# A change to a kernel

A Trainium2 kernel in raw Bass. Each change is traced through the code before it is run; then its result is given, and at the end why.

## The inputs

The reference program's inputs, by name, type and shape:

~~~text
x: float32 [4, 256, 128, 128]
L0_conv_conv1_w: float32 [256, 256]
L0_conv_bn1_s: float32 [256]
L0_conv_bn1_b: float32 [256]
L0_conv_q_w: float32 [32, 256]
L0_conv_q_b: float32 [32]
L0_conv_k_w: float32 [32, 256]
L0_conv_k_b: float32 [32]
L0_conv_v_w: float32 [256, 256]
L0_conv_v_b: float32 [256]
L0_conv_att_gamma: float32 []
L0_conv_bn2_s: float32 [256]
L0_conv_bn2_b: float32 [256]
L0_conv_conv2_w: float32 [256, 256]
L0_conv_bn3_s: float32 [256]
L0_conv_bn3_b: float32 [256]
~~~

## The kernel

This version passes the check below. Parts that the changes do not touch are left out, as marked.

~~~python
import concourse.bass as bass
from concourse import mybir
from contextlib import ExitStack
F32 = mybir.dt.float32
F16 = mybir.dt.float16
I32 = mybir.dt.int32
ACT = mybir.ActivationFunctionType
ALU = mybir.AluOpType
AX = mybir.AxisListType
B, C, H, D = 4, 256, 128, 32
S = H // 2
N = S * S
P = 128
CH = C // P
IB = 512
NB = N // IB
IT = IB // P
JT = N // P
JC = N // IB
EU = IT * JC
PU = EU // 2
JP = JC // 2
LOWEST = -3.0e38
BR = IB // S
UR = 8
DR = 8
PIECES = 4
VB = 2
VU = JT // VB
LOG_P = 8.0
SHIFT = 256.0
V_TOP = 2.0 ** 14
BN = 1.0 / (1.0 + 1e-5) ** 0.5
DN, DV, UP = 6, 5, 5
V_OF = (3, 2, 3, 2, 2, 2, 2, 2)
def attention_block_kernel(nc, x, w1, s1, b1, wq, bq, wk, bk, wv, bv, gamma, s2, b2, w2, s3, b3,
                           ident_d, down_w, up_w, out):
    with ExitStack() as ctx:
        def sb(name, shape, dt=F32):
            return ctx.enter_context(nc.sbuf_tensor(name, shape, dt))
        def bank(name):
            return ctx.enter_context(nc.psum_tensor(name, [P, 512], F32))
        def sem(name):
            return ctx.enter_context(nc.semaphore(name))
        xr = sb("xr", [P, NB, CH, BR, S])
        a = sb("a", [P, CH, N])
        ks = sb("ks", [P, N], F16)
        qs = sb("qs", [P, N], F16)
        qm = sb("qm", [3 * D, IB], F16)
        kd = sb("kd", [3 * D, JP * IB], F16)
        k_even = sb("k_even", [2 * D, IB])
        k_diff = sb("k_diff", [2 * D, IB])
        above = sb("above", [P, 2, IB])
        vh = sb("vh", [P, JT, C + 2], F16)
        vl = sb("vl", [P, JT, C], F16)
        ph = sb("ph", [P, 4, IB], F16)
        pl = sb("pl", [P, 4, IB], F16)
        osb = sb("osb", [P, IT, C])
        hbuf = sb("hbuf", [P, CH, IB])
        win = sb("win", [P, 2, CH, BR + 2, S])
        xres = sb("xres", [P, 4, UR, H])
        xin = sb("xin", [P, 2, DR, H])
        rd = sb("rd", [P, UR // 2 + 1, S])
        rt = sb("rt", [P, UR // 2, 2, S])
        y2 = sb("y2", [P, UR, S])
        cd = sb("cd", [P, UR, S + 1])
        ct = sb("ct", [P, UR, S, 2])
        dd = sb("dd", [P, DR // 2, S])
        w1t = sb("w1t", [P, CH, C])
        wvt = sb("wvt", [P, CH, C])
        w2t = sb("w2t", [P, CH, C])
        wva = sb("wva", [P, CH, C])
        wqk = sb("wqk", [P, CH, 4 * D])
        ident = sb("ident", [P, P])
        ident_h = sb("ident_h", [P, P], F16)
        dw = sb("dw", [P, S])
        uw = sb("uw", [P, S, 2])
        par = sb("par", [P, 8, CH])
        S1, B1, S2, B2, S3, B3, BV = range(7)
        gam = sb("gam", [P, 1])
        qkb = sb("qkb", [P, 1])
        mx = sb("mx", [P, IT, JC])
# ... lines 83 to 108 left out
        c1_rdy, c1_done = sem("c1_rdy"), sem("c1_done")
        qk_rdy, qk_hi, qk_done = sem("qk_rdy"), sem("qk_hi"), sem("qk_done")
        v_rdy, vh_rdy, v_done, vscale = sem("v_rdy"), sem("vh_rdy"), sem("v_done"), sem("vscale")
        amax_part, amax_rdy, bound_row, bound_one, bound_all = (
            sem(n) for n in ("amax_part", "amax_rdy", "bound_row", "bound_one", "bound_all"))
        qm_rdy, emx_rdy, emx_free, m_link, mt_rdy, m_rdy = (
            sem(n) for n in ("qm_rdy", "emx_rdy", "emx_free", "m_link", "mt_rdy", "m_rdy"))
        kd_step, kd_rdy, above_in, above_rdy = sem("kd_step"), sem("kd_rdy"), sem("above_in"), sem("above_rdy")
        et_rdy, p_rdy, pl_rdy, pv_done = sem("et_rdy"), sem("p_rdy"), sem("pl_rdy"), sem("pv_done")
        acc_rdy, rl_rdy, acc_out, acc_out_v = sem("acc_rdy"), sem("rl_rdy"), sem("acc_out"), sem("acc_out_v")
        ot_rdy, ot_done, h_rdy = sem("ot_rdy"), sem("ot_done"), sem("h_rdy")
        cv_rdy, y_rdy = sem("cv_rdy"), sem("y_rdy")
        late_v = sem("late_v")
        def at_least(eng, s, value):
            if isinstance(value, int) and value <= 0:
                return
            eng.wait_ge(s, value)
        def walk(enter, block, leave):
            for b in range(B):
                enter(b)
                for n in range(NB):
                    block(b, n, n)
                leave(b)
        def held(eng, value):
            return value if isinstance(value, int) else eng.snap(value)
        def is_first(b):
            return isinstance(b, int) and b == 0
        def is_last(b, c):
            return isinstance(b, int) and b == B - 1 and c == NB - 1
        def maxima_before(b, n):
            return b * (EU + PU * (NB - 1)) + (EU + (n - 1) * PU if not (isinstance(n, int) and n == 0) else 0)
        def pairs_before(b, n):
            return b * (PU * (NB - 1)) + (n - 1) * PU
        def first_maxima(b, i):
            return ((emx, et[0])[i % 2], i - 1) if is_first(b) else ((emx, *et)[i % 3], i - 2)
        def weighted(i):
            return (wrk, et[1])[i % 2][:, :].rearrange("p (r c) -> p r c", c=H)
        def up_pieces(b, n, c):
            for j in range(PIECES):
                back = 3 if j < 3 else 2
                g = b * NB + n
                if isinstance(g, int) and g < back:
                    continue
                wrap = c < back
                yield (j, g * PIECES - 11 + j, b - 1 if wrap else b, n + NB - back if wrap else n - back,
                       (c - back) % 2, (1 + j) % PIECES)
            if is_last(b, c):
                for j in range(PIECES, PIECES + MORE_LAST):
                    yield j, (NB * B - 1) * PIECES - 11 + j, b, n - 2, (n - 2) % 2, (1 + j) % PIECES
        def late_piece(u):
            chunk = u // PIECES
            return (u + 3) % 4, B - 1, chunk - (B - 1) * NB, chunk % 2, u % PIECES
        def xslot(j):
            return (j + 1) % 4
        def piece_rows(n, k):
            return k % 2, (n * (2 * BR) + (k // 2) * UR)
        def dram_rows(t, b, half, row, rows):
            v = t[bass.ds(b, 1), half * P:(half + 1) * P, bass.ds(row, rows), :]
            return v.rearrange("o p r c -> (o p) r c")
        def v_before(ck):
            return sum(V_OF[:ck])
        def p_before(ck):
            return PIECES * ck - v_before(ck)
        V_ALL, P_ALL = v_before(NB), p_before(NB)
        XRES_FIRST = [(V_ALL - s + 3) // 4 for s in range(4)]
        assert P_ALL % 2 == 0
        def down_count(b, d):
            return (b - 1) * (DN * NB * PIECES) + DN * (P_ALL + d)
# ... lines 177 to 179 left out
        def _(sp):
            sp.dma_start(dw[:], down_w.partition_broadcast(P)).then_inc(dw_ld, 16)
            def load_weights():
                sp.dma_start(ident[:], ident_d).then_inc(wts_ld, 16)
                for dst, t in ((osb[:, 0:2, :], w1), (osb[:, 2:4, :], wv), (hbuf[:, :, 0:C], w2)):
                    sp.dma_start(dst, t.rearrange("(o p) c -> p o c", p=P)).then_inc(wts_ld, 16)
                sp.dma_start(hbuf[0:D, 0, C:2 * C], wk).then_inc(wts_ld, 16)
                sp.dma_start(hbuf[0:D, 1, C:2 * C], wq).then_inc(wts_ld, 16)
# ... lines 188 to 201 left out
            for d in (*FIRST_LOADS, *(d for d in range(NB * PIECES) if d not in FIRST_LOADS)):
# ... lines 203 to 207 left out
                if j < V_OF[ck]:
                    i = v_before(ck) + j
                    at_least(sp, down_v, DV * (i - 3))
                    sp.dma_start(xres[:, i % 4], src).then_inc(xres_ld[i % 4], 16)
                else:
                    i = p_before(ck) + j - V_OF[ck]
                    at_least(sp, down_p, DN * (i - 1))
                    sp.dma_start(xin[:, i % 2], src).then_inc(xin_ld[i % 2], 16)
            def load_shortcut(j, u, b, n, k):
                half, row = piece_rows(n, k)
                s = xslot(j)
                uses = (u - s) // 4 if isinstance(u, int) else None
                at_least(sp, stored[s], (u - s) * 4 if uses is None else uses * 16)
                if isinstance(u, int) and u < 4:
                    sp.wait_ge(down_v, DV * V_ALL)
                sp.dma_start(xres[:, s], dram_rows(x, b, half, row, UR)).then_inc(xres_ld[s], 16)
            def enter(b):
                pass
            def blk(b, n, c):
                ups = {j: (u, ub, un, k) for j, u, ub, un, _, k in up_pieces(b, n, c)}
                for j in range(PIECES):
                    if not (isinstance(b, int) and b == B - 1):
                        i = n * PIECES + j
                        sp.wait_ge(down_p, down_count(b + 1, i - 1))
                        sp.dma_start(xin[:, j % 2], dram_rows(x, b + 1, j % 2, (n * 2 + j // 2) * DR, DR)).then_inc(
                            xin_ld[j % 2], 16)
                    if j in ups:
                        load_shortcut(j, *ups[j])
                for j in range(PIECES, len(ups)):
                    load_shortcut(j, *ups[j])
            def leave(b):
                pass
# ... lines 240 to 245 left out
        def down_piece(eng, ops, s, count, src, tmp, dst, first_small_row):
            pair = src.rearrange("p (r two) c -> p r two c", two=2)
            even, odd = pair[:, :, 0, :], pair[:, :, 1, :]
            rw = dw[:, bass.ds(first_small_row, DR // 2)].unsqueeze(2).broadcast_to([P, DR // 2, H])
            cw = dw[:, :].unsqueeze(1).broadcast_to([P, DR // 2, S])
            cols = even.rearrange("p r (c two) -> p r c two", two=2)
            ops.tensor_tensor(odd, odd, even, ALU.subtract).then_inc(s, 1)
            eng.wait_ge(s, count + 1)
            ops.tensor_tensor(odd, odd, rw, ALU.mult).then_inc(s, 1)
            eng.wait_ge(s, count + 2)
            ops.tensor_tensor(even, even, odd, ALU.add).then_inc(s, 1)
            eng.wait_ge(s, count + 3)
            ops.tensor_tensor(tmp, cols[:, :, :, 1], cols[:, :, :, 0], ALU.subtract).then_inc(s, 1)
            eng.wait_ge(s, count + 4)
            ops.tensor_tensor(tmp, tmp, cw, ALU.mult).then_inc(s, 1)
            eng.wait_ge(s, count + 5)
            ops.tensor_tensor(dst, cols[:, :, :, 0], tmp, ALU.add).then_inc(s, 1)
        def up_chain(eng, ops, s, base, n, par_, k, buffers, added):
            rd_, rt_, y2_, cd_, ct_ = buffers
            half, q = k % 2, k // 2
            w = win[:, par_, half, q * (BR // 2):q * (BR // 2) + BR // 2 + 2, :]
            R = UR // 2
            ops.tensor_tensor(rd_, w[:, 1:R + 2, :], w[:, 0:R + 1, :], ALU.subtract).then_inc(s, 1)
            eng.wait_ge(s, base + 1)
            first = n * BR + q * R
            for parity in range(2):
                wt = uw[:, bass.ds(first, R), parity:parity + 1].broadcast_to([P, R, S])
                last = ops.tensor_tensor(rt_[:, :, parity, :], rd_[:, parity:parity + R, :], wt, ALU.mult)
            last.then_inc(s, 1)
            eng.wait_ge(s, base + 2)
            at_least(eng, up_v, added * 2)
            mid = w[:, 1:R + 1, :].unsqueeze(2).broadcast_to([P, R, 2, S])
            ops.tensor_tensor(y2_.rearrange("p (r two) c -> p r two c", two=2), mid, rt_, ALU.add).then_inc(s, 1)
            eng.wait_ge(s, base + 3)
            ops.tensor_tensor(cd_[:, :, 1:S], y2_[:, :, 1:S], y2_[:, :, 0:S - 1], ALU.subtract).then_inc(s, 1)
            eng.wait_ge(s, base + 4)
            at_least(eng, up_added, added * 2)
            for parity in range(2):
                wt = uw[:, :, parity].unsqueeze(1).broadcast_to([P, UR, S])
                last = ops.tensor_tensor(ct_[:, :, :, parity], cd_[:, :, parity:parity + S], wt, ALU.mult)
            last.then_inc(s, 1)
        @block.gpsimd
        def _(pool):
            ops = nc.gpsimd
            ops.memset(ks[3 * D:P, :], SHIFT).then_inc(mem_ok, 1)
            pool.wait_ge(mem_ok, 1)
            ops.memset(vh[:, :, C:C + 2], 1.0).then_inc(mem_ok, 1)
            pool.wait_ge(mem_ok, 2)
            ops.memset(ones[:], 1.0).then_inc(mem_ok, 1)
            pool.wait_ge(mem_ok, 3)
            ops.memset(cd[:], 0.0).then_inc(mem_ok, 1)
            pool.wait_ge(mem_ok, 4)
            ops.memset(ones_d[:], 1.0).then_inc(mem_ok, 1)
            pool.wait_ge(mem_ok, 5)
            pool.wait_ge(dw_ld, 16)
            for i, (ck, j) in enumerate((ck, j) for ck in range(NB) for j in range(V_OF[ck], PIECES)):
                pool.wait_ge(xin_ld[i % 2], 16 * (i // 2 + 1))
                small = (2 * ck + j // 2) * (DR // 2)
                down_piece(pool, ops, down_p, DN * i, xin[:, i % 2], dd[:],
                           xr[:, ck, j % 2, (j // 2) * (DR // 2):(j // 2 + 1) * (DR // 2), :], small)
            pool.wait_ge(par_ld, 16 * N_PAR)
            def up_piece(u, n, par_, k, base, added):
                up_chain(pool, ops, up_p, base, n, par_, k, (rd[:], rt[:], y2[:], cd[:], ct[:]), added)
            def enter(b):
                if not (isinstance(b, int) and b == B - 1):
                    pool.wait_ge(c1_rdy, b * (2 * NB) + 2 * NB)
            def blk(b, n, c):
                ups = {j: (u, un, pr, k) for j, u, _, un, pr, k in up_pieces(b, n, c)}
                g = b * NB + n
                for j in range(max(PIECES, len(ups))):
                    if j in ups:
                        if j == 3:
                            pool.wait_ge(y_rdy, g * 2)
                        u = ups[j][0]
                        up_piece(*ups[j], u * UP, u)
                    if not (isinstance(b, int) and b == B - 1):
                        i = n * PIECES + j
                        fills = P_ALL // 2
                        pool.wait_ge(xin_ld[j % 2], b * (16 * NB * PIECES // 2) + n * 32 + (16 * (fills + j // 2 + 1)))
                        small = (n * 2 + j // 2) * (DR // 2)
                        dst = xr[:, bass.ds(n, 1), j % 2, (j // 2) * (DR // 2):(j // 2 + 1) * (DR // 2), :]
                        down_piece(pool, ops, down_p, down_count(b + 1, i), xin[:, j % 2], dd[:],
                                   dst.rearrange("p o r c -> p (o r) c"), small)
            def leave(b):
                pass
            walk(enter, blk, leave)
            before = LATE
            for i, u in enumerate(LATE_POOL):
                _, _, un, pr, k = late_piece(u)
                if u == LATE_POOL_LAST_CHUNK:
                    pool.wait_ge(y_rdy, 2 * NB * B)
                up_piece(u, un, pr, k, (LATE + i) * UP, before)
                before = LATE + LATE_ORDER.index(u) + 1
        @block.scalar
        def _(act):
            ops = nc.scalar
            def weights_of(s, t):
                act.wait_ge(et_rdy, s + 1)
                at_least(act, pv_done, s - 3)
                ops.activation(ph[:, t % 4, :], et[t % 2][:, :], ACT.Exp)
                ops.activation(et[t % 2][:, :], et[t % 2][:, :], ACT.Exp).then_inc(p_rdy, 1)
            def difference_above(b, n, u):
                p = u // 2
                act.wait_ge(above_in, pairs_before(b, n) + (p + 1))
                if p > 1:
                    act.wait_ge(emx_free, maxima_before(b, n) + (p - 1))
                ops.activation(above[:, p % 2, :], (emx, wrk)[MAX_BANK[u]][:, :], ACT.Relu).then_inc(above_rdy, 1)
            def relu_h(chunk, half):
                act.wait_ge(ot_done, chunk * 2 + (half + 1))
                ops.activation(hbuf[:, half, :], hbuf[:, half, :], ACT.Relu, bias=par[:, B2, half:half + 1],
                               scale=par[:, S2, half:half + 1]).then_inc(h_rdy, 1)
            def bn3(chunk, par_, half, first, last):
                act.wait_ge(cv_rdy, chunk * 2 + (half + 1))
                if half == 0:
                    at_least(act, up_p, (chunk - 1) * (UP * PIECES))
                    at_least(act, y_rdy, chunk * 2)
                new, old = win[:, par_, half], win[:, 1 - par_, half]
                cv = wrk[:, :].rearrange("p (r c) -> p r c", c=S)
# ... lines 364 to 366 left out
                if not first:
                    ops.copy(new[:, 0, :], old[:, BR, :])
                for dst, src in jobs + [(new[:, 1:BR + 1, :], cv)]:
                    done = ops.activation(dst, src, ACT.Identity, bias=par[:, B3, half:half + 1], scale=par[:, S3, half:half + 1])
                done.then_inc(y_rdy, 1)
            def final_relu(j, i):
                act.wait_ge(up_added, i * 2 + 2)
                ops.activation(xres[:, xslot(j)], xres[:, xslot(j)], ACT.Relu).then_inc(up_relu, 1)
            def store(j, i, b, n, k):
                half, row = piece_rows(n, k)
                act.wait_ge(up_relu, i + 1)
                act.dma_start(dram_rows(out, b, half, row, UR), xres[:, xslot(j)]).then_inc(stored[xslot(j)], 16)
            def weight_rows(ck, js):
                for j in js:
                    i = v_before(ck) + j
                    x8 = xres[:, i % 4]
                    ev = weighted(i)
                    act.wait_ge(xres_ld[i % 4], 16 * (i // 4 + 1))
                    at_least(act, down_v, DV * (i - 1))
                    for r in range(DR // 2):
                        w = ((2 * ck + j // 2) * (DR // 2) + r) / (S - 1)
                        ops.activation(ev[:, r, :], x8[:, 2 * r, :], ACT.Copy, scale=1.0 - w)
                        last = ops.activation(x8[:, 2 * r + 1, :], x8[:, 2 * r + 1, :], ACT.Copy, scale=w)
                    last.then_inc(rows_w, 1)
            for ck in range(2):
                weight_rows(ck, range(V_OF[ck]))
            act.wait_ge(par_ok, PAR_OPS)
            def conv1_out(b, ck, oh):
                u = 2 * ck + oh
                act.wait_ge(c1_rdy, b * (2 * NB) + (u + 1))
                ops.activation(a[:, oh, ck * IB:(ck + 1) * IB], acc[bank_of("conv1", u)][:, :], ACT.Relu,
                               bias=par[:, B1, oh:oh + 1], scale=par[:, S1, oh:oh + 1]).then_inc(c1_done, 1)
            def qk_high(b, ck):
                cs = slice(ck * IB, (ck + 1) * IB)
                act.wait_ge(qk_rdy, b * NB + (ck + 1))
                ps = acc[bank_of("qk", ck)]
                if ck % 2 == 0:
                    at_least(act, qk_done, b * NB + ck)
                    ops.copy(k_even[:, :], ps[0:2 * D, :])
                ops.activation(ks[0:2 * D, cs], ps[0:2 * D, :], ACT.Identity, bias=qkb[0:2 * D, :])
                ops.activation(qs[0:2 * D, cs], ps[2 * D:4 * D, :], ACT.Identity, bias=qkb[2 * D:4 * D, :])
                ops.activation(qs[2 * D:3 * D, cs], ps[2 * D:3 * D, :], ACT.Identity,
                               bias=qkb[2 * D:3 * D, :]).then_inc(qk_hi, 1)
            def values_high(b, v):
                if v == 0:
                    act.wait_ge(vscale, b * 4 + 4)
                act.wait_ge(v_rdy, b * VU + (v + 1))
                ops.activation(vh[:, v * VB:(v + 1) * VB, 0:C], acc[bank_of("values", v)][:, :].rearrange("p (j c) -> p j c", c=C),
                               ACT.Copy, scale=vg[:, 2:3]).then_inc(vh_rdy, 1)
            def enter(b):
                for kind, i in A_SEQUENCE:
                    if kind == "conv1":
                        if is_first(b) and i // 2 + 2 < NB:
                            js = range(V_OF[i // 2 + 2])
                            weight_rows(i // 2 + 2, js[2:] if i % 2 else js[:2])
                        conv1_out(b, i // 2, i % 2)
                        if i == 1 and not is_first(b):
                            for half in range(2):
                                relu_h(b * NB - 1, half)
                    elif kind == "qk":
                        qk_high(b, i)
                    elif kind == "values":
                        values_high(b, i)
                    elif kind == "energies":
                        weights_of(b * (NB * JT) + i, i)
            def blk(b, n, c):
                g = held(act, b * NB + n)
                s0 = held(act, g * JT)
                ups = {j: (u, ub, un, k) for j, u, ub, un, _, k in up_pieces(b, n, c)}
                before = {}
                if not (isinstance(g, int) and g < 3):
                    before = {j: (u, ub, un, k) for j, u, ub, un, _, k in
                              (up_pieces(b, n - 1, c - 1) if c else up_pieces(b - 1, NB - 1, NB - 1))}
                t_cv, t_relu = (T_CV_LAST, T_RELU_LAST) if is_last(b, c) else (T_CV, T_RELU if c < NB - 1 else T_RELU_7)
                for t in range(JT):
                    if c > 0 and t in (T_OT[0] + 2, T_OT[1] + 2):
                        relu_h(g - 1, T_OT.index(t - 2))
                    if t in (t_cv[0] + 1, t_cv[1] + 1) and not (isinstance(g, int) and g == 0):
                        bn3(g - 1, (c - 1) % 2, t_cv.index(t - 1), c == 1, c == 0)
                    if t in t_relu and t_relu.index(t) in ups:
                        final_relu(t_relu.index(t), ups[t_relu.index(t)][0])
                    if t - 1 in t_relu and t_relu.index(t - 1) in ups:
                        store(t_relu.index(t - 1), *ups[t_relu.index(t - 1)])
                    if t == T_RELU_BEFORE and 3 in before:
                        final_relu(3, before[3][0])
                    if t == T_RELU_BEFORE + 1 and 3 in before:
                        store(3, *before[3])
                    if t == JT - 1:
                        for it in range(IT - 1):
                            act.wait_ge(rl_rdy, g * IT + (it + 1))
                            ops.activation(osb[:, it, :], acc[it][:, 0:C], ACT.Copy, scale=rl[:, it:it + 1]).then_inc(acc_out, 1)
                    if c < NB - 1:
                        for u in EMAX_AT[t]:
                            if u % 2 == 0:
                                difference_above(b, n + 1, u)
                    if t + AHEAD < JT or c < NB - 1:
                        weights_of(s0 + (t + AHEAD), (t + AHEAD) % JT)
            def leave(b):
                pass
# ... lines 466 to 479 left out
        def _(dve):
            ops = nc.vector
            ops.memset(qs[3 * D:P, :], 0.0).then_inc(memv_ok, 1)
            def balance():
                dve.wait_ge(wts_ld, 16 * 6)
                dve.wait_ge(par_ld, 16 * N_PAR)
                ops.tensor_reduce(ws[:], hbuf[0:D, :, C:2 * C], AX.X, ALU.add, apply_absolute_value=True).then_inc(even_step, 1)
                ops.scalar_tensor_tensor(wb[:], wb[:], -1.0, wb[:], ALU.mult, ALU.max).then_inc(even_step, 1)
                dve.wait_ge(even_step, 2)
                ops.tensor_tensor(ws[:], ws[:], wb[:], ALU.add).then_inc(size_part, 1)
                dve.wait_ge(size_sum, 1)
                ops.tensor_scalar(even_f[:, 0:2], acc[3][:, 4 * D:4 * D + 2], 1e-30, None, ALU.max).then_inc(even_step, 1)
# ... lines 492 to 497 left out
                dve.wait_ge(even_step, 6)
                ops.tensor_scalar(even_i[:, 1:2], even_i[:, 0:1], 0.5, 63.5, ALU.mult, ALU.add).then_inc(even_step, 1)
                dve.wait_ge(even_step, 7)
                ops.tensor_scalar(even_i[:, 0:1], even_i[:, 1:2], -1.0, 254.0, ALU.mult, ALU.add).then_inc(even_step, 1)
                dve.wait_ge(even_step, 8)
                ops.tensor_scalar(even_i[:, 2:4], even_i[:, 0:2], 23, None, ALU.logical_shift_left).then_inc(even_step, 1)
                dve.wait_ge(even_step, 9)
            def transposed_weights():
# ... lines 506 to 515 left out
                for i in range(2):
                    rows = slice(i * 2 * D, (i + 1) * 2 * D)
                    ops.tensor_scalar(qkb[rows, :], qkb[rows, :], even_i[rows, 2 + i:3 + i].bitcast(F32), None,
                                      ALU.mult).then_inc(par_ok, 1)
# ... lines 520 to 522 left out
            def first_down(ck):
                for j in range(V_OF[ck]):
                    i = v_before(ck) + j
                    odd = xres[:, i % 4].rearrange("p (r two) (c k) -> p r two c k", two=2, k=2)[:, :, 1]
                    ev = weighted(i).rearrange("p r (c k) -> p r c k", k=2)
                    right, step = rd[:, 0:DR // 2, :], rt[:, :, 0, :]
                    cw = dw[:, :].unsqueeze(1).broadcast_to([P, DR // 2, S])
                    dst = xr[:, ck, j % 2, (j // 2) * (DR // 2):(j // 2 + 1) * (DR // 2), :]
                    dve.wait_ge(rows_w, i + 1)
                    ops.tensor_tensor(ev[:, :, :, 0], odd[:, :, :, 0], ev[:, :, :, 0], ALU.add).then_inc(down_v, 1)
                    ops.tensor_tensor(right, odd[:, :, :, 1], ev[:, :, :, 1], ALU.add).then_inc(down_v, 1)
                    dve.wait_ge(down_v, DV * i + 2)
                    ops.tensor_tensor(ev[:, :, :, 1], right, ev[:, :, :, 0], ALU.subtract).then_inc(down_v, 1)
                    dve.wait_ge(down_v, DV * i + 3)
                    ops.tensor_tensor(step, ev[:, :, :, 1], cw, ALU.mult).then_inc(down_v, 1)
                    dve.wait_ge(down_v, DV * i + 4)
                    ops.tensor_tensor(dst, step, ev[:, :, :, 0], ALU.add).then_inc(down_v, 1)
            dve.wait_ge(dw_ld, 16)
            first_down(0)
# ... lines 542 to 548 left out
            dve.wait_ge(par_ok, 4)
            ops.tensor_tensor(par[:, B2, :], par[:, B2, :], par[:, BV, :], ALU.add).then_inc(par_ok, 1)
            first_down(1)
            def row_max(b, u, bank):
                dve.wait_ge(emx_rdy, maxima_before(b, 0) + (u + 1))
                ops.reduce_max(mx[:, u % IT, u // IT:u // IT + 1], bank[:, :], AX.X).then_inc(emx_free, 1)
            def pair_max(b, n, u):
                p = u // 2
                dve.wait_ge(emx_rdy, maxima_before(b, n) + (p + 1))
                dve.wait_ge(above_rdy, pairs_before(b, n) + (p + 1))
                ops.tensor_tensor_reduce(above[:, p % 2, :], (emx, wrk)[MAX_BANK[u]][:, :], above[:, p % 2, :], 1.0, LOWEST,
                                         ALU.add, ALU.max, mx[:, p % IT, p // IT:p // IT + 1]).then_inc(emx_free, 1)
            def shift(g, b, n):
                dve.wait_ge(emx_free, maxima_before(b, n) + (PU if n else EU))
                ops.reduce_max(m4, mx[:, :, 0:JP if n else JC], AX.X).then_inc(m_link, 1)
                dve.wait_ge(m_link, g * 4 + 1)
                ops.tensor_scalar(mn, m4, -1.0 / SHIFT, LOG_P / SHIFT, ALU.mult, ALU.add).then_inc(m_link, 1)
                ops.tensor_scalar(mhl[:, :, 0], m4, -1.0 / SHIFT, LOG_P / SHIFT, ALU.mult, ALU.add).then_inc(m_link, 1)
                dve.wait_ge(m_link, g * 4 + 3)
                ops.tensor_tensor(mhl[:, :, 1], mn, mhl[:, :, 0], ALU.subtract).then_inc(m_link, 1)
            def shift_rows(g, n):
                dve.wait_ge(mt_rdy, g + 1)
                ops.tensor_copy(qs[3 * D:3 * D + 2, bass.ds(n * IB, IB)], wrk[0:2, :]).then_inc(m_rdy, 1)
            def low_parts(s, t):
                dve.wait_ge(p_rdy, s + 1)
                at_least(dve, pv_done, s - 3)
                ops.tensor_tensor(pl[:, t % 4, :], et[t % 2][:, :], ph[:, t % 4, :], ALU.subtract).then_inc(pl_rdy, 1)
            def copy_queries(n):
                ops.tensor_copy(qm[:, :], qs[0:3 * D, bass.ds(n * IB, IB)]).then_inc(qm_rdy, 1)
            def residual(chunk, n, half):
                dve.wait_ge(ot_rdy, chunk * 2 + (half + 1))
                at_least(dve, cv_rdy, chunk * 2)
                ops.scalar_tensor_tensor(hbuf[:, half, :], wrk[:, :], vg[:, 3:4], a[:, half, bass.ds(n * IB, IB)], ALU.mult,
                                         ALU.add).then_inc(ot_done, 1)
            def add_piece(j, u, part):
                if part == 0:
                    dve.wait_ge(up_p, u * UP + UP)
                add_part(j, u, part, u, y2, ct)
            def add_part(j, u, part, i, y2, ct):
                rs = slice((part % 2) * (UR // 2), (part % 2 + 1) * (UR // 2))
                xs = xres[:, xslot(j), rs, :]
                if part == 0:
                    dve.wait_ge(xres_ld[xslot(j)], (u - xslot(j)) * 4 + 16 * (XRES_FIRST[xslot(j)] + 1))
                if part < 2:
                    xs4 = xs.rearrange("p r (c two) -> p r c two", two=2)
                    ops.tensor_tensor(xs4, xs4, y2[:, rs].unsqueeze(3).broadcast_to([P, UR // 2, S, 2]), ALU.add).then_inc(up_v, 1)
                else:
                    dve.wait_ge(up_v, i * 2 + (part - 1))
                    ops.tensor_tensor(xs, xs, ct[:, rs].rearrange("p r c two -> p r (c two)"), ALU.add).then_inc(up_added, 1)
            def qk_low(b, ck):
                cs = slice(ck * IB, (ck + 1) * IB)
                dve.wait_ge(qk_hi, b * NB + (ck + 1))
                ps = acc[bank_of("qk", ck)]
                ops.tensor_copy(ks[2 * D:3 * D, cs], ks[0:D, cs])
                if ck % 2:
                    ops.tensor_tensor(k_diff[:, :], ps[0:2 * D, :], k_even[:, :], ALU.subtract).then_inc(kd_step, 1)
                for t, r in ((ks, slice(D, 2 * D)), (qs, slice(2 * D, 3 * D))):
                    last = ops.scalar_tensor_tensor(t[r, cs], ps[r, :], qkb[r, :], t[r, cs], ALU.add, ALU.subtract)
                last.then_inc(qk_done, 1)
                if ck % 2:
                    m, ds = ck // 2, slice(ck // 2 * IB, (ck // 2 + 1) * IB)
                    dve.wait_ge(kd_step, (b * JP + m) * 2 + 1)
                    ops.tensor_copy(kd[0:2 * D, ds], k_diff[:, :]).then_inc(kd_step, 1)
                    dve.wait_ge(kd_step, (b * JP + m) * 2 + 2)
                    ops.tensor_copy(kd[2 * D:3 * D, ds], kd[0:D, ds])
                    ops.tensor_tensor(kd[D:2 * D, ds], k_diff[D:2 * D, :], kd[D:2 * D, ds], ALU.subtract).then_inc(kd_rdy, 1)
                if ck == 0:
                    dve.wait_ge(qk_done, b * NB + 1)
                    copy_queries(0)
            def largest_a(b, ck):
                dve.wait_ge(c1_done, b * (2 * NB) + (2 * ck + 2))
                ops.reduce_max(am[:, ck, :], a[:, :, ck * IB:(ck + 1) * IB], AX.X).then_inc(amax_part, 1)
            def values_low(b, v):
                dve.wait_ge(vh_rdy, b * VU + (v + 1))
                js = slice(v * VB, (v + 1) * VB)
                ops.scalar_tensor_tensor(vl[:, js, :], acc[bank_of("values", v)][:, :].rearrange("p (j c) -> p j c", c=C),
                                         vg[:, 2:3], vh[:, js, 0:C], ALU.mult, ALU.subtract).then_inc(v_done, 1)
            def enter(b):
                for kind, i in V_SEQUENCE:
                    if kind == "conv1":
                        if i % 2 == 0 and is_first(b) and i // 2 + 2 < NB:
                            first_down(i // 2 + 2)
                    elif kind == "qk":
                        if i < NB - 1:
                            largest_a(b, i)
                        qk_low(b, i)
                    elif kind == "max":
                        row_max(b, i, first_maxima(b, i)[0])
                        if i == EU - 1:
                            shift(b * NB, b, 0)
                    elif kind == "bound_row":
                        largest_a(b, NB - 1)
                        dve.wait_ge(amax_part, b * NB + NB)
                        ops.reduce_max(am1[:], am[:].rearrange("p k h -> p h k"), AX.X).then_inc(amax_rdy, 1)
                    elif kind == "bound_all":
                        dve.wait_ge(bound_row, b + 1)
                        ops.reduce_max(vb[:], wrk[0:1, 0:C], AX.X).then_inc(bound_one, 1)
                    elif kind == "scale":
                        dve.wait_ge(bound_all, b + 1)
                        ops.tensor_scalar(vg[:, 0:1], wrk[:, C:C + 1], 1e-30, None, ALU.max).then_inc(vscale, 1)
                        dve.wait_ge(vscale, b * 4 + 1)
                        ops.reciprocal(vg[:, 1:2], vg[:, 0:1]).then_inc(vscale, 1)
                        ops.tensor_scalar(vg[:, 3:4], vg[:, 0:1], gam[:, 0:1], 1.0 / V_TOP, ALU.mult, ALU.mult).then_inc(vscale, 1)
                        dve.wait_ge(vscale, b * 4 + 2)
                        ops.tensor_scalar(vg[:, 2:3], vg[:, 1:2], V_TOP, None, ALU.mult).then_inc(vscale, 1)
                        dve.wait_ge(vscale, b * 4 + 4)
                    elif kind == "values":
                        values_low(b, i)
                    elif kind == "shift_rows":
                        shift_rows(b * NB, 0)
                    elif kind == "energies" and i < 2:
                        low_parts(b * (NB * JT) + i, i)
            def row_sum(g, it):
                if it < IT - 1:
                    dve.wait_ge(acc_rdy, g * (IT - 1) + (it + 1))
                else:
                    dve.wait_ge(pv_done, g * JT + JT)
                ops.reciprocal(rl[:, it:it + 1], acc[it][:, C:C + 1]).then_inc(rl_rdy, 1)
            def blk(b, n, c):
                g = held(dve, b * NB + n)
                s0 = held(dve, g * JT)
                more = c < NB - 1
                ups = {j: u for j, u, _, _, _, _ in up_pieces(b, n, c)}
                if more:
                    copy_queries(n + 1)
                for t in range(JT):
                    if more and t == T_MT + 1:
                        shift_rows(g + 1, n + 1)
                    if more and t == T_SHIFT:
                        shift(g + 1, b, n + 1)
                    units = [u for u in EMAX_AT[t] if u % 2] if more else []
                    if units and len(EMAX_AT[t]) == 1:
                        pair_max(b, n + 1, units[0])
                    if t == JT - 1:
                        for it in range(IT):
                            row_sum(g, it)
                        dve.wait_ge(rl_rdy, g * IT + IT)
                        ops.tensor_scalar(osb[:, IT - 1, :], acc[IT - 1][:, 0:C], rl[:, IT - 1:IT], None,
                                          ALU.mult).then_inc(acc_out_v, 1)
                    if t + 2 < JT or more:
                        low_parts(s0 + (t + 2), (t + 2) % JT)
                    if units and len(EMAX_AT[t]) == 2:
                        pair_max(b, n + 1, units[0])
                    if c > 0 and t in (T_OT[0] + 1, T_OT[1] + 1):
                        residual(g - 1, n - 1, T_OT.index(t - 1))
                    t_add = T_ADD_LAST if is_last(b, c) else T_ADD if more else T_ADD_7
                    for j in ups:
                        for part in range(4):
                            if t == t_add[j][part]:
                                add_piece(j, ups[j], part)
            def leave(b):
                for half in range(2):
                    residual(b * NB + (NB - 1), NB - 1, half)
# ... lines 702 to 709 left out
            ops.memset(cd_, 0.0).then_inc(late_v, 1)
            done = 1
            for i, u in enumerate(LATE_ORDER):
                j, _, un, pr, k = late_piece(u)
# ... lines 714 to 716 left out
                else:
                    dve.wait_ge(y_rdy, 2 * min(NB * B, u // PIECES + (2 if k > 1 else 1)))
                    dve.wait_ge(late_v, done)
                    up_chain(dve, ops, late_v, done, un, pr, k, buffers, LATE + i)
                    done += UP
                    dve.wait_ge(late_v, done)
                    y2_c, ct_c = buffers[2], buffers[4]
                for part in range(4):
                    add_part(j, u, part, LATE + i, y2_c, ct_c)
        @block.tensor
        def _(pe):
# ... lines 728 to 746 left out
            def max_unit(b, u, bank, before):
                jc, it = divmod(u, IT)
                if u == 0:
                    pe.wait_ge(qm_rdy, b * NB + 1)
                at_least(pe, emx_free, maxima_before(b, 0) + before)
                mm(bank[:, :], qm[:, it * P:(it + 1) * P], ks[0:3 * D, jc * IB:(jc + 1) * IB], start=True,
                   stop=True).then_inc(emx_rdy, 1)
            def bank_free(b, n, before):
                if before is not None:
                    p, taken = divmod(before, 2)
                    if taken:
                        pe.wait_ge(emx_free, maxima_before(b, n) + (p + 1))
                    else:
                        pe.wait_ge(above_rdy, pairs_before(b, n) + (p + 1))
            def pair_unit(b, n, g, u):
                p, taken = divmod(u, 2)
                m, it = divmod(p, IT)
                bank = (emx, wrk)[MAX_BANK[u]]
                if u == 0:
                    pe.wait_ge(qm_rdy, g + 1)
                    pe.wait_ge(kd_rdy, b * JP + JP)
                bank_free(b, n, MAX_BEFORE[u])
                keys = ks[0:3 * D, 2 * m * IB:(2 * m + 1) * IB] if taken else kd[:, m * IB:(m + 1) * IB]
                mm(bank[:, :], qm[:, it * P:(it + 1) * P], keys, start=True,
                   stop=True).then_inc(emx_rdy if taken else above_in, 1)
            def shift_transposes(g):
                pe.wait_ge(m_link, g * 4 + 4)
                for it in range(IT):
                    last = mm(wrk[0:2, it * P:(it + 1) * P], mhl[:, it, :], ident_h[:, :], start=True, stop=True)
                last.then_inc(mt_rdy, 1)
            def energies(s, t, n):
                at_least(pe, pl_rdy, s - 1)
                mm(et[t % 2][:, :], ks[0:3 * D + 2, t * P:(t + 1) * P], qs[0:3 * D + 2, bass.ds(n * IB, IB)], start=True,
                   stop=True).then_inc(et_rdy, 1)
            def out_transposes(g, half):
                pe.wait_ge(acc_out, g * (IT - 1))
                pe.wait_ge(acc_out_v, g)
                if not half:
                    at_least(pe, y_rdy, g * 2 - 2)
                if half:
                    pe.wait_ge(ot_done, g * 2 - 1)
                for it in range(IT):
                    last = nc.tensor.transpose(wrk[:, it * P:(it + 1) * P], osb[:, it, half * P:(half + 1) * P], ident[:, :])
                last.then_inc(ot_rdy, 1)
            def conv2(chunk, half):
                pe.wait_ge(h_rdy, chunk * 2 + 2)
                if half:
                    pe.wait_ge(y_rdy, chunk * 2 + 1)
                for h in range(CH):
                    last = mm(wrk[:, :], w2t[:, h, half * P:(half + 1) * P], hbuf[:, h, :], start=h == 0, stop=h == CH - 1)
                last.then_inc(cv_rdy, 1)
            def conv1(b, ck, oh):
                if oh == 0:
                    if is_first(b):
                        pe.wait_ge(down_v, DV * v_before(ck + 1))
                        pe.wait_ge(down_p, DN * p_before(ck + 1))
                    else:
                        pe.wait_ge(down_p, down_count(b, PIECES * (ck + 1)))
                for h in range(CH):
                    last = mm(acc[bank_of("conv1", 2 * ck + oh)][:, :], w1t[:, h, oh * P:(oh + 1) * P], xr[:, ck, h].rearrange("p r c -> p (r c)"),
                              start=h == 0, stop=h == CH - 1)
                last.then_inc(c1_rdy, 1)
            def qk(b, ck):
                pe.wait_ge(c1_done, b * (2 * NB) + (2 * ck + 2))
                for h in range(CH):
                    last = mm(acc[bank_of("qk", ck)][:, :], wqk[:, h, :], a[:, h, ck * IB:(ck + 1) * IB], start=h == 0,
                              stop=h == CH - 1)
                last.then_inc(qk_rdy, 1)
            def values(b, v):
                for jj in range(VB):
                    jt = v * VB + jj
                    for h in range(CH):
                        last = mm(acc[bank_of("values", v)][:, jj * C:(jj + 1) * C], a[:, h, jt * P:(jt + 1) * P], wvt[:, h, :],
                                  start=h == 0, stop=h == CH - 1)
                last.then_inc(v_rdy, 1)
            def bank_read(b, kind, i):
                p = RING.index((kind, i))
                if p < IT - 1:
                    at_least(pe, acc_out, 0 if is_first(b) else b * (NB * (IT - 1)) + (p + 2 - IT))
                    return
                if p < IT:
                    at_least(pe, acc_out_v, b * NB)
                    return
                kind, i = RING[p - 4]
                done, per_batch = {"conv1": (c1_done, 2 * NB), "qk": (qk_done, NB), "values": (v_done, VU)}[kind]
                pe.wait_ge(done, b * per_batch + (i + 1))
            def enter(b):
                for kind, i in SEQUENCE:
                    if kind == "max":
                        if i % IT == 0:
                            pe.wait_ge(qk_done, b * NB + (i // IT + 1))
                        max_unit(b, i, *first_maxima(b, i))
                    elif kind == "bound_row":
                        pe.wait_ge(amax_rdy, b + 1)
                        at_least(pe, ot_done, b * (2 * NB))
                        for h in range(CH):
                            last = mm(wrk[0:1, 0:C], am1[:, h:h + 1], wva[:, h, :], start=h == 0, stop=h == CH - 1)
                        last.then_inc(bound_row, 1)
                    elif kind == "bound_all":
                        pe.wait_ge(bound_one, b + 1)
                        mm(wrk[:, C:C + 1], ones[0:1, :], vb[0:1, 0:1], start=True, stop=True).then_inc(bound_all, 1)
                    elif kind == "shift":
                        pe.wait_ge(vscale, b * 4 + 1)
                        shift_transposes(b * NB)
                    elif kind == "energies":
                        if i == 0:
                            pe.wait_ge(m_rdy, b * NB + 1)
                        energies(b * (NB * JT) + i, i, 0)
                    elif kind in ("conv1", "qk", "values"):
                        bank_read(b, kind, i)
                        if kind == "conv1":
                            conv1(b, i // 2, i % 2)
                            if i < 2 and not is_first(b):
                                out_transposes(b * NB, i)
                        elif kind == "qk":
                            qk(b, i)
                        else:
                            values(b, i)
            def blk(b, n, c):
                g = held(pe, b * NB + n)
                s0 = held(pe, g * JT)
                more = c < NB - 1
                t_cv = T_CV_LAST if is_last(b, c) else T_CV
                for steps in [(t,) for t in range(JT - 2)] + [(JT - 2, JT - 1)]:
                    t, t_end = steps[0], steps[-1]
                    units = list(EMAX_AT[t]) if more else []
                    ahead = [u + AHEAD for u in steps if u + AHEAD < JT or more]
                    for it in range(IT):
                        if t == 0:
                            if c == 0:
                                pe.wait_ge(v_done, b * VU + (VU - IT + 1 + it))
                            elif it < IT - 1:
                                pe.wait_ge(acc_out, g * (IT - 1) + (it - 2))
                            else:
                                pe.wait_ge(acc_out_v, g)
                        pt = slice(it * P, (it + 1) * P)
                        for tt in steps:
                            if it == 0:
                                pe.wait_ge(pl_rdy, s0 + (tt + 1))
                            mm(acc[it][:, 0:C + 1], ph[:, tt % 4, pt], vh[:, tt, 0:C + 1], start=tt == 0, stop=False)
                            mm(acc[it][:, 0:C], ph[:, tt % 4, pt], vl[:, tt, :], start=False, stop=False)
                            last = mm(acc[it][:, 0:C + 1], pl[:, tt % 4, pt], vh[:, tt, 0:C + 1], start=False, stop=tt == JT - 1)
                        if it == IT - 1:
                            last.then_inc(pv_done, len(steps))
                        elif t_end == JT - 1:
                            last.then_inc(acc_rdy, 1)
                        if ahead and (it == 2 or it == 0 and len(ahead) == 2):
                            e = ahead.pop(0)
                            if e == JT:
                                pe.wait_ge(m_rdy, g + 2)
                            energies(s0 + e, e % JT, n + e // JT)
                        if units and it in ((1,) if len(EMAX_AT[t]) == 1 else (0, 3)):
                            u = units.pop(0)
                            if u == FIRST_IN_WRK:
                                at_least(pe, ot_done, g * 2)
                            if u == FIRST_AFTER_CONV2:
                                at_least(pe, y_rdy, g * 2)
                            pair_unit(b, n + 1, g + 1, u)
                    if c > 0 and t in T_OT:
                        out_transposes(g, T_OT.index(t))
                    if t in t_cv and not (isinstance(g, int) and g == 0):
                        if more and t == T_CV[0]:
                            bank_free(b, n + 1, LAST_BEFORE_CONV2)
                        conv2(g - 1, t_cv.index(t))
                    if more and t == T_MT:
                        shift_transposes(g + 1)
            def batch(b):
                enter(b)
                blk(b, 0, 0)
                with pe.Fori(1, NB - 1) as n:
                    blk(b, n, 1)
                blk(b, NB - 1, NB - 1)
# ... lines 919 to 926 left out
FIRST_LOADS = (0, 3, 1, 2, 6, 4)
N_PAR = 15
PAR_OPS = 5
def _sequence(vector):
    seq = []
    for ck in range(NB):
# ... lines 933 to 937 left out
    row, one, scale, qk = ("bound_row", 0), ("bound_all", 0), ("scale", 0), ("qk", NB - 1)
# ... lines 939 to 948 left out
SEQUENCE, V_SEQUENCE = _sequence(False), _sequence(True)
A_SEQUENCE = [x for x in SEQUENCE if x != ("values", 0)]
A_SEQUENCE.insert(A_SEQUENCE.index(("qk", NB - 1)) + 1, ("values", 0))
RING = [x for x in SEQUENCE if x[0] in ("conv1", "qk", "values")]
assert [RING.index(("values", VU - IT + i)) % IT for i in range(IT)] == list(range(IT))
def bank_of(kind, i):
    return RING.index((kind, i)) % 4
AHEAD = 3
T_OT = (1, 5)
T_CV = (20, 22)
T_WRK = (8, T_CV[0])
EMAX_AT, MAX_BANK, MAX_BEFORE = [], [], []
# ... lines 961 to 974 left out
FIRST_IN_WRK = _wrk_units[0]
LAST_BEFORE_CONV2 = max(_u for _u in _wrk_units if _u < EMAX_AT[T_CV[0]][0])
FIRST_AFTER_CONV2 = min(_u for _u in _wrk_units if _u > EMAX_AT[T_CV[1]][0])
T_SHIFT = 26
T_MT = 27
T_ADD = ((4, 5, 6, 8), (12, 13, 14, 16), (18, 20, 21, 22), (28, 28, 29, 29))
T_RELU = (9, 17, 24)
T_ADD_7 = ((4, 5, 6, 8), (14, 15, 16, 17), (22, 23, 24, 25), (29, 30, 31, 31))
T_RELU_7 = (9, 19, 27)
T_RELU_BEFORE = 1
MORE_LAST = 2
T_CV_LAST = (12, 14)
T_ADD_LAST = ((1, 3, 4, 5), (7, 8, 9, 10), (11, 12, 13, 14), (20, 21, 22, 23), (25, 26, 27, 28), (30, 30, 31, 31))
T_RELU_LAST = (6, 11, 16, 24, 29)
LATE = PIECES * (NB * B - 1) - 11 + PIECES + MORE_LAST
LATE_ORDER = tuple(LATE + i for i in (0, 2, 1, 4, 3, 6, 5, 8, 7))
LATE_POOL = tuple(LATE + i for i in (0, 1, 3, 5, 7))
LATE_POOL_LAST_CHUNK = PIECES * (NB * B - 1) - 2
assert sorted(LATE_ORDER) == list(range(LATE, PIECES * NB * B)) and LATE_POOL_LAST_CHUNK in LATE_POOL
_INS = ['x', 'L0_conv_conv1_w', 'L0_conv_bn1_s', 'L0_conv_bn1_b', 'L0_conv_q_w', 'L0_conv_q_b', 'L0_conv_k_w',
        'L0_conv_k_b', 'L0_conv_v_w', 'L0_conv_v_b', 'L0_conv_att_gamma', 'L0_conv_bn2_s', 'L0_conv_bn2_b',
        'L0_conv_conv2_w', 'L0_conv_bn3_s', 'L0_conv_bn3_b']
def kernel(**inputs):
# ... lines 998 to 1002 left out
    def put(name, a):
        arrays[name] = a
        args.append(nc.dram_tensor(name, a.shape, mybir.dt.from_np(a.dtype), kind="ExternalInput").ap())
# ... lines 1006 to 1012 left out
    out = nc.dram_tensor("out", (B, C, H, H), F32, kind="ExternalOutput").ap()
# ... lines 1014 to 1017 left out
~~~

## The check

Each version is built for the chip and then run in the instruction-level simulator with its race detector on. The run must end, and the outputs must be finite and agree with the reference within bounds. A version can fail by a data race, a semaphore race, a deadlock, NaN or inf, wrong values, a read of memory that it has not written, or a refusal by the build. The simulator fills memory that was never written with NaN and refuses most reads of bytes that still belong to an earlier tile.

## Change 1, to the kernel above

~~~diff
--- before.py
+++ after.py
@@ -48,8 +48,8 @@
         qs = sb("qs", [P, N], F16)
         qm = sb("qm", [3 * D, IB], F16)
         kd = sb("kd", [3 * D, JP * IB], F16)
-        k_even = sb("k_even", [2 * D, IB])
-        k_diff = sb("k_diff", [2 * D, IB])
+        k_hi = sb("k_hi", [D, IB])
+        k_lo = sb("k_lo", [D, IB])
         above = sb("above", [P, 2, IB])
         vh = sb("vh", [P, JT, C + 2], F16)
         vl = sb("vl", [P, JT, C], F16)
@@ -306,7 +306,21 @@
             pool.wait_ge(par_ld, 16 * N_PAR)
             def up_piece(u, n, par_, k, base, added):
                 up_chain(pool, ops, up_p, base, n, par_, k, (rd[:], rt[:], y2[:], cd[:], ct[:]), added)
+            def key_differences(b, m):
+                even, odd = (slice(c * IB, (c + 1) * IB) for c in (2 * m, 2 * m + 1))
+                ds = slice(m * IB, (m + 1) * IB)
+                done = (b * JP + m) * 4
+                pool.wait_ge(qk_done, b * NB + 2 * m + 2)
+                ops.tensor_tensor(kd[:, ds], ks[0:3 * D, odd], ks[0:3 * D, even], ALU.subtract).then_inc(kd_step, 1)
+                ops.tensor_tensor(k_hi[:, :], ks[0:D, odd], ks[0:D, even], ALU.subtract).then_inc(kd_step, 1)
+                ops.tensor_tensor(k_lo[:, :], ks[D:2 * D, odd], ks[D:2 * D, even], ALU.subtract).then_inc(kd_step, 1)
+                pool.wait_ge(kd_step, done + 2)
+                ops.tensor_tensor(k_hi[:, :], k_hi[:, :], kd[0:D, ds], ALU.subtract).then_inc(kd_step, 1)
+                pool.wait_ge(kd_step, done + 4)
+                ops.tensor_tensor(kd[D:2 * D, ds], k_hi[:, :], k_lo[:, :], ALU.add).then_inc(kd_rdy, 1)
             def enter(b):
+                for m in range(JP):
+                    key_differences(b, m)
                 if not (isinstance(b, int) and b == B - 1):
                     pool.wait_ge(c1_rdy, b * (2 * NB) + 2 * NB)
             def blk(b, n, c):
@@ -400,9 +414,6 @@
                 cs = slice(ck * IB, (ck + 1) * IB)
                 act.wait_ge(qk_rdy, b * NB + (ck + 1))
                 ps = acc[bank_of("qk", ck)]
-                if ck % 2 == 0:
-                    at_least(act, qk_done, b * NB + ck)
-                    ops.copy(k_even[:, :], ps[0:2 * D, :])
                 ops.activation(ks[0:2 * D, cs], ps[0:2 * D, :], ACT.Identity, bias=qkb[0:2 * D, :])
                 ops.activation(qs[0:2 * D, cs], ps[2 * D:4 * D, :], ACT.Identity, bias=qkb[2 * D:4 * D, :])
                 ops.activation(qs[2 * D:3 * D, cs], ps[2 * D:3 * D, :], ACT.Identity,
@@ -600,18 +611,9 @@
                 dve.wait_ge(qk_hi, b * NB + (ck + 1))
                 ps = acc[bank_of("qk", ck)]
                 ops.tensor_copy(ks[2 * D:3 * D, cs], ks[0:D, cs])
-                if ck % 2:
-                    ops.tensor_tensor(k_diff[:, :], ps[0:2 * D, :], k_even[:, :], ALU.subtract).then_inc(kd_step, 1)
                 for t, r in ((ks, slice(D, 2 * D)), (qs, slice(2 * D, 3 * D))):
                     last = ops.scalar_tensor_tensor(t[r, cs], ps[r, :], qkb[r, :], t[r, cs], ALU.add, ALU.subtract)
                 last.then_inc(qk_done, 1)
-                if ck % 2:
-                    m, ds = ck // 2, slice(ck // 2 * IB, (ck // 2 + 1) * IB)
-                    dve.wait_ge(kd_step, (b * JP + m) * 2 + 1)
-                    ops.tensor_copy(kd[0:2 * D, ds], k_diff[:, :]).then_inc(kd_step, 1)
-                    dve.wait_ge(kd_step, (b * JP + m) * 2 + 2)
-                    ops.tensor_copy(kd[2 * D:3 * D, ds], kd[0:D, ds])
-                    ops.tensor_tensor(kd[D:2 * D, ds], k_diff[D:2 * D, :], kd[D:2 * D, ds], ALU.subtract).then_inc(kd_rdy, 1)
                 if ck == 0:
                     dve.wait_ge(qk_done, b * NB + 1)
                     copy_queries(0)
~~~

### Trace

1. The diff, hunk by hunk.
- Hunk 1: `k_even`, `k_diff` ([64, 512] fp32) become `k_hi`, `k_lo` ([32, 512] fp32, partitions 0 to 31).
- Hunk 2: GpSimd gains `key_differences(b, m)`, called for m = 0..3 in `enter(b)`. It reads `ks` and writes `kd`, `k_hi`, `k_lo`. It waits on `qk_done` and `kd_step`, and increments `kd_step` (4 per m) and `kd_rdy` (1 per m).
- Hunk 3: ScalarE loses the copy into `k_even` and its wait on `qk_done`.
- Hunk 4: VectorE loses the `k_diff` subtract, the writes of `kd`, and all its uses of `kd_step` and `kd_rdy`.

Constants: D = 32, IB = 512, NB = 8, JP = 4.

2. Space. Each new buffer takes 512 × 4 = 2048 bytes per partition, the same as each removed one, so the total is unchanged.

3. Operand legality on GpSimd. All operands are in SBUF, so PSUM access does not arise. The start partitions of the two inputs are:
- op 1: `ks[0:3 * D, odd]` and `ks[0:3 * D, even]`, 0 and 0.
- op 2: 0 and 0.
- op 3: `ks[D:2 * D, ...]` twice, 32 and 32, with output `k_lo` at 0.
- op 4: `k_hi` and `kd[0:D, ds]`, 0 and 0.
- op 5: `k_hi` and `k_lo`, 0 and 0, with output `kd[D:2 * D, ds]` at 32.

The Trainium skill, "VectorE: DVE Perf Modes", describes a compiler check that compares the start partitions of the SBUF inputs. Those match in all five ops. Ops 3 and 5 move data between partitions 32–63 and 0–31. On a GpSimd elementwise op whose output starts on another partition than its inputs, or whose dtypes mix fp16 and fp32, the Trainium skill does not say. A refusal remains possible but is not shown by any printed line.

4. Who writes `ks[0:96]` before op 1 reads it? The wait is `pool.wait_ge(qk_done, b * NB + 2 * m + 2)`, which gives 2 for b=0, m=0, gives 8 for m=3, and gives 32 for b=3, m=3. The value 2m+2 means `qk_low` has finished chunk 2m+1.
- Rows 0:64 come from ScalarE before `qk_hi`, which VectorE waits on.
- Rows 32:64 are rewritten by the `scalar_tensor_tensor` before `last.then_inc(qk_done, 1)`.
- Rows 64:96 come from the `tensor_copy` earlier in the same in-order VectorE queue.

TensorE reads the same rows behind `pe.wait_ge(qk_done, b * NB + (i // IT + 1))`. The new wait covers the chunks that wrote both column ranges, so this read is covered.

5. The `kd_step` counts inside one m, with `done = (b * JP + m) * 4`. For b=0, m=0, done = 0 and ops 1, 2, 3 bring the count to 1, 2, 3.
- `pool.wait_ge(kd_step, done + 2)` waits for 2. Op 4 reads `kd[0:D, ds]` from op 1 and `k_hi` from op 2, the first two increments.
- Op 3 may still be running at that point. If increments could land out of order, the value 2 could be met by ops 1 and 3, but ops 1, 2 and 4 use the same cores for partitions 0–31 in queue order.
- `pool.wait_ge(kd_step, done + 4)` waits for 4, which needs all four increments. It covers `k_lo` from op 3, `k_hi` from op 4, and op 1's write of `kd[32:64]`, which op 5 overwrites.

For b=1, m=2, done = 24 and the waits are 26 and 28. For b=3, m=3, done = 60 and the waits are 62 and 64. The counts agree, and only GpSimd increments this semaphore now.

6. Neighbours across m: is op 5 of m ordered before ops 2 and 3 of m+1?
- Op 5 is `ops.tensor_tensor(kd[D:2 * D, ds], k_hi[:, :], k_lo[:, :], ALU.add).then_inc(kd_rdy, 1)`. It reads `k_hi` and `k_lo` and signals only `kd_rdy`.
- GpSimd never waits on `kd_rdy`. The only printed waiter is TensorE, with `pe.wait_ge(kd_rdy, b * JP + JP)`.
- The next lines on GpSimd, for m=1, are `pool.wait_ge(qk_done, 4)`, op 1, then op 2 writing `k_hi[:, :]` and op 3 writing `k_lo[:, :]`.
- `qk_done` comes from VectorE. After hunk 4, nothing in `qk_low` depends on GpSimd's `kd_step` or `kd_rdy`, so that wait says nothing about op 5.
- The last GpSimd wait on its own work was `kd_step >= 4`, which precedes op 5.

The Trainium skill, "GPSIMD Engine Reference", warns that consecutive Pool instructions are not a barrier between the Q7 cores. A core starts the next instruction as soon as its own share is done, and a wait on the completion semaphore is needed as for a cross-engine dependency. Op 5 reads partitions 0–31 and writes partitions 32–63, so it spans different cores' partitions. Op 2 of m=1 writes partitions 0–31 of `k_hi`. No semaphore lies between that read and that write. The same pair exists for `k_lo` with op 3. This is a write-after-read that nothing orders, first met at b=0 between m=0 and m=1, then at m=2 and m=3, and in every batch.

7. Reuse across batches. For `kd`: op 1 at b=1 waits on `qk_done` ≥ 10. That follows TensorE's `qk(1, 1)`, issued after batch 0's `pair_unit` matmuls, and matmuls complete in program order, so the old `kd` has been read. For `ks`: ScalarE rewrites it at b=1 behind `qk_rdy`, which TensorE increments after it waited for `kd_rdy` ≥ 4. GpSimd's reads of batch 0 are therefore finished.

8. Removed waits. `at_least(act, qk_done, b * NB + ck)` guarded `k_even`, which is gone. The VectorE waits on `kd_step` guarded `k_diff` and `kd`, which VectorE no longer touches. `kd_rdy` still counts 4 per batch, matching `b * JP + JP`.

9. Deadlock. GpSimd reaches `enter(0)` after all its first `down_piece` calls, which themselves wait only on DMA loads and `down_p`. At b ≥ 1, `conv1(b)` needs `down_p` from GpSimd's blocks of batch b−1, which precede `enter(b)`. The `up_piece` calls of those blocks wait for `y_rdy` up to `g * 2` with g = 8(b−1)+7, which is produced inside batch b−1. TensorE needs `kd_rdy` first in `blk(b, 0, 0)`, after all `qk(b)`. The order within `_sequence` is left out. The printed lines show no cycle.

10. Values. Op 1 gives fp16(hi_odd − hi_even) in rows 0:32 and 64:96. Op 5 gives the rounding residue plus lo_odd − lo_even in rows 32:64. The bias in `ks` cancels in the difference. This is the same split that the removed code formed.

11. Weighing. Values, counts and progress hold. The riskiest access is the rewrite of `k_hi` and `k_lo` at m=1 against op 5 of m=0, and no printed line closes it. The missing edge is present on every schedule. A refusal over the partition shift would come earlier but has no support in the printed lines. The forecast is a data race on `k_hi`.

Verdict before the run: it fails with a data race (chance of passing: 27 in 100).

### Result

The version failed with a data race.

~~~text
RaceCondition: Serialization hazard (Pool instruction with Q7 core 2 reading SBUF partitions 32-47 then Pool instruction with Q7 core 0 reading SBUF partitions 32-47): the earlier instruction is Pool instruction #95 and engine Pool is only synchronized with Pool instructions through #93 when the current instruction issues; two Q7 cores both reading, or both writing, the same 16 SBUF partitions at the same time can corrupt data and hang the Pool engine (seen on trn2 hardware). Make the Pool engine wait for the earlier instruction's completion before it issues the current one.
Earlier instruction:
I-767 :  PL TensorTensor wait:S[qk_done]>=2 out=[dt.float16@kd_set:[[2048, 96], [1, 512]]] in=[dt.float16@ks_set+512:[[4096, 96], [1, 512]], dt.float16@ks_set:[[4096, 96], [1, 512]]] op=AluOpType.subtract  update:S[kd_step]++1
Current instruction:
I-769 :  PL TensorTensor out=[dt.float32@k_lo_set:[[512, 32], [1, 512]]] in=[dt.float16@ks_set+131584:[[4096, 32], [1, 512]], dt.float16@ks_set+131072:[[4096, 32], [1, 512]]] op=AluOpType.subtract  update:S[kd_step]++1
~~~

## Trying a fix

The message names I-767 (#95), op 1, whose six cores read `ks[0:3 * D, ...]` from partition 0, so core 2 reads 32-47. I-769, op 3, starts at `ks[D:2 * D, ...]`, so its core 0 reads 32-47. Pool is synchronized through #93 only: the added op 3 has no wait on op 1. A repair needs op 1's completion first; waiting for `done + 1` before op 2 leaves no other `kd_step` increment in flight. `done + 2` can likewise be reached by op 3 in place of op 2; three increments are due there. Op 5 repeats the slip: cores 0 and 1 write `kd[32:64]`, which cores 2 and 3 write in the next op 1, and full-height pieces follow m=3. A `kd_rdy` wait after every op 5 closes both and step 6's reuse.

~~~diff
--- before.py
+++ after.py
@@ -313,10 +313,12 @@
                 pool.wait_ge(qk_done, b * NB + 2 * m + 2)
                 ops.tensor_tensor(kd[:, ds], ks[0:3 * D, odd], ks[0:3 * D, even], ALU.subtract).then_inc(kd_step, 1)
+                pool.wait_ge(kd_step, done + 1)
                 ops.tensor_tensor(k_hi[:, :], ks[0:D, odd], ks[0:D, even], ALU.subtract).then_inc(kd_step, 1)
                 ops.tensor_tensor(k_lo[:, :], ks[D:2 * D, odd], ks[D:2 * D, even], ALU.subtract).then_inc(kd_step, 1)
-                pool.wait_ge(kd_step, done + 2)
+                pool.wait_ge(kd_step, done + 3)
                 ops.tensor_tensor(k_hi[:, :], k_hi[:, :], kd[0:D, ds], ALU.subtract).then_inc(kd_step, 1)
                 pool.wait_ge(kd_step, done + 4)
                 ops.tensor_tensor(kd[D:2 * D, ds], k_hi[:, :], k_lo[:, :], ALU.add).then_inc(kd_rdy, 1)
+                pool.wait_ge(kd_rdy, b * JP + m + 1)
             def enter(b):
                 for m in range(JP):
~~~

Op 3 now issues after op 1 has finished, and nothing follows op 5 until it has finished. The waits ask for 1, 3 and 4 of the four `kd_step` increments, then for one more `kd_rdy`, all already issued by GpSimd, so no wait can block itself. No buffer grows. The remaining risks are an ordering between GpSimd and left-out code, and the values of the fp16 differences; neither shows a fault, so a pass is likely. Chance of passing: 85 in 100.

The patched version passed the check.

The run confirms that the reported pair is gone; the patched version was not run on a chip. It cures the fault and keeps the move to GpSimd. It gives up overlap of ops 1 and 2, of ops 3 and 4, and of op 5 and the Pool instruction after it. No wait was tested alone. "can likewise be reached by op 3 in place of op 2" is doubtful: cores 0 and 1 serve both, op 2 first. The next op 1 writes other `kd` columns, but the rule goes by partitions, so that pair counts.

## Why change 1 failed

The deciding rule comes from the message: two Q7 cores must not both read, or both write, the same 16 partitions at once. On trn2 this has been seen to corrupt data and hang the engine; whether the cores meet depends on timing, and this version was not run on a chip. Before the change VectorE formed `kd`, and the printed GpSimd pieces span all partitions from 0, so one core always served partitions 32-47.

The trace in hindsight. The outcome was reached by a wrong cause. Step 6 decided it, blaming op 5 of m=0 against the rewrite of `k_hi` and `k_lo` at m=1. Cores 0 and 1 serve those partitions in both instructions, each in queue order; whether the detector flags that pair is not run.

Step 11 is false in "a data race on `k_hi`": the reported pair is op 1 and op 3 of m=0. Step 3 saw op 3's partition shift but tested only legality, and step 5 never set op 1 against op 3. Step 6 is also false in "so it spans different cores' partitions": the cores are counted from each operand's start partition, so in op 5 core 0 reads partitions 0-15 and writes 32-47. Step 10 is false in "the same split that the removed code formed": the removed code rounded the fp32 difference taken from PSUM to get the high part, while op 1 rounds the difference of the fp16 high rows. Only the sums of the two parts agree, up to rounding. The counts 2, 8, 32, 24, 60 and 10 recount correctly.

The passing run of the patched version settles step 3's doubt: the build accepts the shift and the mixed dtypes. Step 9 rested partly on the left-out `_sequence`.

To carry over. When work moves to GpSimd and an instruction's operand starts on another partition than those of its neighbours, compare it with every earlier Pool instruction not yet waited for that touches the same 16 partitions through another core, counted from each operand's start, read against read and write against write included, and look for a wait that proves that instruction's completion, or an explicit drain.
